# A change to a kernel

A Trainium2 kernel in raw Bass for eight cores. Each change is traced through the code before it is run; then its result is given, and at the end why.

## The inputs

From the reference program:

~~~python
kernel_name = 'mk_prb_d1_jaxref_2048_a9c745'
~~~

The reference program's inputs, by name, type and shape, before any split over the cores:

~~~text
L0_attn_x: float32 [2, 8192, 2048]
L0_attn_Wq: float32 [2048, 2048]
L0_attn_bq: float32 [2048]
L0_attn_Wk: float32 [2048, 512]
L0_attn_bk: float32 [512]
L0_attn_Wv: float32 [2048, 512]
L0_attn_bv: float32 [512]
L0_attn_Wo: float32 [2048, 2048]
L0_attn_bo: float32 [2048]
L0_ffn_wq_gate: int32 [5632, 2048]
L0_ffn_s_gate: float32 [5632]
L0_ffn_wq_up: int32 [5632, 2048]
L0_ffn_s_up: float32 [5632]
L0_ffn_wq_down: int32 [2048, 5632]
L0_ffn_s_down: float32 [2048]
~~~

## The kernel

This version passes the check below. Parts that the changes do not touch are left out, as marked.

~~~python
import contextlib
import math
import numpy as np
import concourse.bass as bass
import concourse.mybir as mybir
from concourse.bass_utils import run_bass_kernel_spmd
F32 = mybir.dt.float32
BF16 = mybir.dt.bfloat16
I32 = mybir.dt.int32
U8 = mybir.dt.uint8
AF = mybir.ActivationFunctionType
ALU = mybir.AluOpType
AX = mybir.AxisListType
T = 8192
D = 2048
OWN = 2048
NCH = 16
NHT = 44
NDT = 16
EXPS = 1.0 / math.sqrt(128.0)
# ... lines 21 to 29 stand in the diff
UBASE = [0]
for _u in range(64):
    UBASE.append(UBASE[-1] + unit_pairs(_u))
NPAIR = UBASE[64]
def pair_of(n):
    U = 0
# ... lines 36 to 38 left out
PAIRS = [pair_of(_n) for _n in range(NPAIR)]
def pair_c0(n):
    U, i = PAIRS[n]
    return 64 * max(i - 8 * (U // 16), 0)
def acc_count(n):
    U, i = PAIRS[n]
    q = U // 16
    before = UBASE[U] - max(0, U - 16)
# ... lines 47 to 49 left out
class Plan:
    def __init__(self):
        self.pe, self.act, self.dve, self.pool, self.sp = [], [], [], [], []
        self.t = 0.0
        self.bank_free = {6: None, 7: None}
        self.next_bank = 6
        self.items = []
        self.item_end = []
        self.cast_key = []
    def step(self, dur, *job):
        self.pe.append(job)
        self.t += dur
    def on(self, engine, key, *job):
# ... lines 63 to 88 stand in the diff
    p = Plan()
    used = [None] * len(ITEMS)
    def item_done(n):
        used[n] = p.t
# ... lines 93 to 112 left out
    T_end = {}
    def transposes(tau):
        for half in range(2):
# ... lines 116 to 124 stand in the diff
        ht, up = gq.pop(0)
        g_part(ht, 0, up)
# ... lines 127 to 132 left out
    for r in range(NCH):
# ... lines 134 to 142 left out
        for t4 in range(4):
# ... lines 144 to 150 left out
            for _ in range(slots[t4]):
                next_g()
        p.on(p.pool, p.t + 1.0, "vst", r)
        if 3 <= r < 15:
# ... lines 155 to 185 stand in the diff
            _, kind, x = pend.pop(0)
            b = p.next_bank
            w = p.bank_free[b]
            if kind == "L":
# ... lines 190 to 197 stand in the diff
                p.on(p.dve, p.t + 0.1, "qnev", x, b)
                if x % 4 == 3:
                    push(p.t + 1.0, "C1", x // 4)
            elif kind == "C1":
                p.step(0.2, "C1", x, b, w)
                p.bank_free[b] = ("c1", x + 1)
                p.on(p.dve, p.t + 0.1, "c1", x, b)
                push(p.t + 4.5, "C2", x)
            elif kind == "C2":
                p.step(0.1, "C2", x, b, w)
                p.bank_free[b] = ("c2", x + 1)
                p.on(p.dve, p.t + 0.1, "c2", x, b)
    def push(t, kind, x):
        pend.append((t, kind, x))
        pend.sort()
    def bg_pieces(jobs):
        for kind, q, x in jobs:
            total = {"G": 16, "U": 16, "Q": 16, "D": 44, "O": 16}[kind]
            b, w = take_bank()
            j = {"G": NHT * q + x, "U": NHT * q + x, "Q": 16 * q + x, "D": 16 * q + x,
                 "O": 16 * q + x}[kind]
            for k0 in range(0, total, 4):
                p.step(4 * MM, kind, j, b, w if k0 == 0 else None, k0, k0 + 4)
                if kind == "D" and k0 == 20:
                    item_done(ITEM_AT[("D", q, x, 0)])
                if k0 + 4 < total:
                    yield True
                    if 8 <= k0 < total - 4:
                        smalls(True)
            if kind in "GU":
                end_g(j, b, kind == "U", ITEM_AT[("G", q, x, 0)])
            elif kind == "Q":
                item_done(ITEM_AT[("Q", q, x, 0)])
                p.bank_free[b] = ("qev", j + 1)
                p.on(p.act, p.t + 0.05, "qev", j, b)
                p.on(p.dve, p.t + 1.7, "qrope", j)
                if x % 4 == 3:
                    push(p.t + 2.5, "QN", j // 4)
                if x == 15 and q < 3:
                    p.on(p.sp, p.t + 5.0, "qtab", q + 1)
            else:
                last = ITEM_AT[(kind, q, x, 1 if kind == "D" else 0)]
                item_done(last)
                m = RES_AT[(kind, q, x)]
                p.bank_free[b] = ("res", m + 1)
                p.on(p.dve, p.t + 0.1, "rev", m, b)
                p.on(p.pool, p.t + 1.0, "rst", m)
                if m + 4 < len(RES):
                    p.on(p.sp, p.t + 4.0, "res", m + 4)
            if kind == "U" and x == NHT - 1 and q < 3:
                p.on(p.sp, p.t + 0.1, "xnT", q + 1)
            yield True
        yield False
# ... lines 251 to 263 stand in the diff
        p.step(MM * (2 * 512 - 2 * c0 - (32 if i >= 8 * (U // 16) else 0)) / 512, "AV", n)
        if n % 4 == 3:
            b = n // 4
            if b + 3 < NPAIR // 4:
                p.on(p.sp, p.t + 0.2, "kv", b + 3)
        if i == unit_pairs(U) - 1:
            push(p.t + 4.0, "L", U)
# ... lines 271 to 284 stand in the diff
        att_total = sum(4 * (512 - pair_c0(n)) / 512 for n in pairs) * MM
        reserve = 24.0
        bg = bg_pieces(jobs)
# ... lines 288 to 294 stand in the diff
        b0 = bg_done
        def fill(upto):
            nonlocal more, bg_done
            while more and bg_done < upto:
# ... lines 299 to 304 stand in the diff
            p.step(dur, "S", n)
            p.on(p.act, p.t + 0.05, "exp", n)
            U, i = PAIRS[n]
# ... lines 308 to 312 left out
                p.on(p.dve, p.t + 1.5, "uend", U)
# ... lines 314 to 319 stand in the diff
        for n in range(pairs[-1] - AV_LAG + 1, pairs[-1] + 1):
            fill(bg_done + 1.0)
# ... lines 322 to 342 stand in the diff
    def dram_in(name, shape, dt=F32):
        return nc.dram_tensor(name, shape, dt, kind="ExternalInput").ap()
    x_in = dram_in("x_perm", [T, D])
# ... lines 346 to 350 left out
    wgu_in = dram_in("wgu8", [128, NHT, 4096], U8)
# ... lines 352 to 355 left out
    outT = nc.dram_tensor("outT", [D, OWN], F32, kind="ExternalOutput").ap()
# ... lines 357 to 364 stand in the diff
    def put(name, shape, dt, nbytes):
        nonlocal pos
        ap = at(name, pos, shape, dt)
        pos += (nbytes + 31) & ~31
        return ap
    xnT = put("xnT", [128, 16 * 512], BF16, 16384)
    xnT3 = xnT.rearrange("p (a c) -> p a c", a=16)
    gu_off = pos
    guT = put("guT", [128, NHT * 512], BF16, 45056)
    gu3 = guT.rearrange("p (a c) -> p a c", a=NHT)
    wbf = [put(f"wbf{i}", [128, 4096], BF16, 8192) for i in range(3)]
    kb = put("kb", [128, 512], F32, 2048)
    t1 = put("t1", [128, 512], F32, 2048)
# ... lines 378 to 382 left out
    mask_f, ident_f = cst[:, 0:128], cst[:, 128:256]
# ... lines 384 to 386 left out
    ident_bf = put("ident_bf", [128, 128], BF16, 256)
# ... lines 388 to 397 left out
    nkr = put("nkr", [128, 4], F32, 16)
# ... lines 399 to 416 stand in the diff
    own = put("own", [128, 16 * 128], BF16, 4096)
    own3 = own.rearrange("p (a c) -> p a c", a=16)
    vst = [put(f"vst{i}", [128, 2048], BF16, 4096) for i in range(2)]
    vst4 = [v.rearrange("p (g t d) -> p g t d", g=4, t=4) for v in vst]
# ... lines 421 to 432 stand in the diff
    qT = [put(f"qT{i}", [128, 512], BF16, 1024) for i in range(QR)]
    fold = put("fold", [128, 512], F32, 2048)
    qtab = put("qtab_s", [128, 1024], F32, 4096)
    feat = [put(f"feat{i}", [128, 512], BF16, 1024) for i in range(QF)]
# ... lines 437 to 439 left out
    acc3 = acc.rearrange("p (e c) -> p e c", e=2)
# ... lines 441 to 448 stand in the diff
    BK = [P[:, 512 * i: 512 * (i + 1)] for i in range(8)]
# ... lines 450 to 460 left out
        kind, q, x, half = ITEMS[n]
# ... lines 462 to 468 left out
    with contextlib.ExitStack() as stack:
        def sem(name):
            return stack.enter_context(nc.semaphore(name))
        s_cst = sem("const_ld")
        s_ini = sem("dve_init")
        s_xl = [sem(f"x_ld{i}") for i in range(4)]
# ... lines 475 to 480 left out
        s_rs = sem("rstd")
        s_nm = sem("normalized")
# ... lines 483 to 498 left out
        s_nrun = sem("k_norm_running")
# ... lines 500 to 505 stand in the diff
        s_U = sem("up_mm")
# ... lines 507 to 521 left out
        s_qr = sem("q_rope")
# ... lines 523 to 537 left out
        s_hi = sem("sum_hi")
# ... lines 539 to 546 stand in the diff
                return
            kind, count = w
            if kind == "gu":
                e.wait_ge(s_gu, count)
            elif kind == "a":
                e.wait_ge(s_a, count)
            elif kind == "qev":
                e.wait_ge(s_qsq, count)
            elif kind == "res":
# ... lines 556 to 561 stand in the diff
                e.wait_ge(s_c1, count)
            elif kind == "c2":
                e.wait_ge(s_c2, count)
        def wait_item_read(e, n):
            kind, count = item_uses(n)
            if kind == "U":
                e.wait_ge(s_U, count)
            elif kind == "Q":
                e.wait_ge(s_Q, count)
            elif kind == "O":
                e.wait_ge(s_O, count)
            elif kind == "Dh":
# ... lines 574 to 586 stand in the diff
            e.dma_start(out=cst[:], in_=cst_in[:, :]).then_inc(s_cst, 16)
            for kind, n in SP_ORDER:
                if kind == "x":
                    if n < 4:
# ... lines 591 to 600 stand in the diff
                    e.dma_start(out=wkvf[n % 4][:], in_=wkv_in[n * 128:(n + 1) * 128, :]
                                ).then_inc(s_wkl[n % 4], 16)
                elif kind == "tab":
                    if n:
                        e.wait_ge(s_krt, 4 * n)
# ... lines 606 to 619 stand in the diff
                    elif wk == "Q":
                        src, dst = wq_in[:, x], rawf[n % 3][:]
                    else:
                        src, dst = wo_in[:, x], rawf[n % 3][:]
                    e.dma_start(out=dst, in_=src).then_inc(s_wl[n % 3], 16)
# ... lines 625 to 673 left out
            for i in range(4):
                e.wait_ge(s_rst[i], 16 * (len(RES) // 4))
        def gpsimd_program(e):
# ... lines 677 to 686 stand in the diff
                                        op1=ALU.mult).then_inc(s_nw, 1)
# ... lines 688 to 697 left out
                    e.tensor_scalar(out=rstd[k][:], in0=yy[k][:], scalar1=-1.0, scalar2=None,
                                    op0=ALU.mult).then_inc(s_rs, 1)
# ... lines 700 to 709 left out
                elif kind == "own":
# ... lines 711 to 716 left out
                                  ).then_inc(s_own, 1)
# ... lines 718 to 734 stand in the diff
                    dst = z_scr if rk == "D" else outT
                    e.dma_start(out=dst[dt * 128:(dt + 1) * 128, q * 512:(q + 1) * 512],
                                in_=res[n % 4][:]).then_inc(s_rst[n % 4], 16)
            for i in range(4):
                e.wait_ge(s_rst[i], 16 * (len(RES) // 4))
        def vector_program(e):
# ... lines 741 to 743 left out
            e.tensor_scalar(out=hsg[:], in0=sgs, scalar1=0.5, scalar2=None, op0=ALU.mult)
# ... lines 745 to 766 stand in the diff
                    bn.then_inc(s_bn, 1)
                    e.wait_ge(s_bn, n + 1)
                    e.bn_aggr(out=mv[k][:], in_=st[k][:]).then_inc(s_ag, 1)
                    e.wait_ge(s_ag, n + 1)
                    e.tensor_scalar(out=hv[k][:], in0=mv[k][:, 1:2], scalar1=LN_EPS, scalar2=0.5,
                                    op0=ALU.add, op1=ALU.mult).then_inc(s_hv, 1)
# ... lines 773 to 776 left out
                    e.tensor_scalar(out=yy[k].bitcast(I32), in0=sh[k][:], scalar1=-1.0,
                                    scalar2=RSQRT_MAGIC, op0=ALU.mult,
                                    op1=ALU.add).then_inc(s_y0, 1)
# ... lines 780 to 795 left out
                elif kind == "vev":
# ... lines 797 to 800 left out
                    e.tensor_tensor(out=vst4[r % 2][:, :, t4, :],
                                    in0=BK[2 + n % 2].rearrange("p (g d) -> p g d", g=4),
                                    in1=bvb.rearrange("p (g d) -> p g d", g=4),
                                    op=ALU.add).then_inc(s_ve, 1)
                elif kind == "nev":
# ... lines 806 to 813 left out
                    if n % 4 == 3:
                        e.tensor_copy(
                            out=nkq[n // 4].rearrange("p (g r) -> p g r", g=4),
                            in_=nkr.unsqueeze(2).to_broadcast([128, 4, 4]))
# ... lines 818 to 825 stand in the diff
                                      in_=src[:, 0:1024]).then_inc(s_cA, 1)
                    else:
                        w = 2048 if wk == "G" else 1408
                        e.tensor_scalar(out=wbf[n % 3][:, 0:w], in0=src[:, 0:w],
                                        scalar1=-128.0, scalar2=None,
                                        op0=ALU.add).then_inc(s_cA, 1)
                elif kind == "a":
# ... lines 833 to 835 left out
                    e.scalar_tensor_tensor(out=aa[:], in0=tt[:], scalar=1.0, in1=BK[job[2]],
                                           op0=ALU.add, op1=ALU.mult).then_inc(s_a, 1)
                elif kind == "gu":
# ... lines 839 to 846 stand in the diff
                                           scalar=gsc[:, ht:ht + 1], in1=aa[:],
                                           op0=ALU.mult, op1=ALU.mult).then_inc(s_gu, 1)
                elif kind == "qrope":
# ... lines 850 to 852 left out
                    if n:
# ... lines 854 to 859 stand in the diff
                    e.tensor_tensor(out=t2[64:128, :], in0=kb[0:64, :],
# ... lines 861 to 868 stand in the diff
                        e.wait_ge(s_S, UBASE[n - QR + 1])
                    e.tensor_tensor(out=qT[n % QR][:], in0=t1[:], in1=t2[:],
                                    op=ALU.add).then_inc(s_qr, 1)
# ... lines 872 to 930 left out
                elif kind == "acc":
# ... lines 932 to 949 left out
                    else:
                        e.tensor_tensor(out=acc3[:, :, c0:512], in0=acc3[:, :, c0:512],
                                        in1=pb3[n % 4][:, :, c0:512],
                                        op=ALU.add).then_inc(s_acc, 1)
                elif kind == "uend":
                    e.wait_ge(s_acc, acc_count(UBASE[n + 1] - 1))
                    e.tensor_tensor(out=fold[:], in0=acc[:, 0:512], in1=acc[:, 512:1024],
                                    op=ALU.add).then_inc(s_fold, 1)
# ... lines 958 to 962 left out
                    e.tensor_tensor(out=lo[:], in0=fold[:], in1=hi[:],
# ... lines 964 to 980 stand in the diff
                    if rk == "D":
                        e.wait_ge(s_D, 16 * q + dt + 1)
                        e.scalar_tensor_tensor(out=res[n % 4][:], in0=BK[job[2]],
                                               scalar=sds[:, dt:dt + 1], in1=res[n % 4][:],
                                               op0=ALU.mult, op1=ALU.add).then_inc(s_rev, 1)
                    else:
                        e.wait_ge(s_O, 16 * q + dt + 1)
                        e.scalar_tensor_tensor(out=res[n % 4][:], in0=BK[job[2]],
                                               scalar=bos[:, dt:dt + 1], in1=res[n % 4][:],
                                               op0=ALU.add, op1=ALU.add).then_inc(s_rev, 1)
        def scalar_program(e):
            e.wait_ge(s_ini, 2)
# ... lines 993 to 1005 stand in the diff
                    if tau < 4:
                        dst = xnT3[:, 8 * half:8 * half + 8, tau * 128:(tau + 1) * 128]
                    else:
                        r, jj = (tau - 4) // 4, (tau - 4) % 4
                        dst = xc3[:, 8 * half:8 * half + 8, jj * 128:(jj + 1) * 128]
                        if r == 0:
                            e.wait_ge(s_nm, 4)
# ... lines 1013 to 1018 left out
                elif kind == "wkvc":
                    e.wait_ge(s_wkl[n % 4], 16 * (n // 4 + 1))
                    e.copy(out=wkv3[:, n, :], in_=wkvf[n % 4][:]).then_inc(s_wkc, 1)
                elif kind == "kev":
# ... lines 1023 to 1027 left out
                    e.activation(out=kb[:], in_=bank, func=AF.Identity,
                                 bias=bks[:, g:g + 1]).then_inc(s_kb, 1)
                    if r:
                        e.wait_ge(s_N, r)
                    e.activation(out=sq[g][:], in_=bank, func=AF.Square,
                                 bias=bks[:, g:g + 1]).then_inc(s_ksq, 1)
# ... lines 1034 to 1041 stand in the diff
                               in_=src[:, 1024:2048]).then_inc(s_cB, 1)
                    else:
                        a, w = (2048, 4096) if wk == "G" else (1408, 2816)
                        e.activation(out=wbf[n % 3][:, a:w], in_=src[:, a:w],
                                     func=AF.Identity, bias=n128[:]).then_inc(s_cB, 1)
                elif kind == "tanh":
                    ht = n % NHT
# ... lines 1049 to 1051 left out
                    e.activation(out=tt[:], in_=BK[job[2]], func=AF.Tanh,
                                 scale=hsg[:, ht:ht + 1]).then_inc(s_tanh, 1)
# ... lines 1054 to 1087 left out
        def tensor_program(e):
            for job in PE_ORDER:
# ... lines 1090 to 1140 left out
                elif kind in "GU":
                    q, ht = n // NHT, n % NHT
                    _, _, b, w, k0, k1 = job
                    it = ITEM_AT[("G", q, ht, 0)]
# ... lines 1145 to 1158 stand in the diff
                                       lhsT=wbf[it % 3][:, wo_ + dt * 128:wo_ + (dt + 1) * 128],
# ... lines 1160 to 1162 left out
                elif kind == "Q":
                    q, h = n // 16, n % 16
                    _, _, b, w, k0, k1 = job
# ... lines 1166 to 1173 stand in the diff
                        qmm = e.matmul(out=BK[b], lhsT=wbf[it % 3][:, dt * 128:(dt + 1) * 128],
# ... lines 1175 to 1177 left out
                elif kind == "D":
                    q, dt = n // 16, n % 16
                    _, _, b, w, k0, k1 = job
                    if k0 == 0:
                        wait_bank(e, w)
                        if dt == 0:
                            e.wait_ge(s_gu, NHT * (q + 1))
                    for ht in range(k0, k1):
# ... lines 1186 to 1193 stand in the diff
                            dmm.then_inc(s_Dh, 1)
                        elif ht == 43:
                            dmm.then_inc(s_D, 1)
                elif kind == "O":
                    q, dt = n // 16, n % 16
                    _, _, b, w, k0, k1 = job
# ... lines 1200 to 1207 stand in the diff
                        omm = e.matmul(out=BK[b], lhsT=wbf[it % 3][:, ft * 128:(ft + 1) * 128],
                                       rhs=feat[(16 * q + ft) % QF][:], start=(ft == 0),
# ... lines 1210 to 1212 left out
                elif kind == "QN":
                    _, _, b, w = job
# ... lines 1215 to 1277 left out
                elif kind == "L":
                    _, _, b, w = job
                    wait_bank(e, w)
                    e.wait_ge(s_lo, n + 1)
                    for t4 in range(4):
                        e.matmul(out=BK[b][:, t4:t4 + 1], lhsT=hi[:, t4 * 128:(t4 + 1) * 128],
                                 rhs=ones_bf[:, 0:1], start=True, stop=False)
                        lmm = e.matmul(out=BK[b][:, t4:t4 + 1],
# ... lines 1286 to 1291 stand in the diff
        blk.vector(vector_program)
# ... lines 1293 to 1314 left out
    wk = np.asarray(L0_attn_Wk, dtype=np.float32)
# ... lines 1316 to 1374 left out
~~~

## The check

Each version is built for the chip and then run in the instruction-level simulator with its race detector on. The run must end, and the outputs must be finite and agree with the reference within bounds. A version can fail by a data race, a semaphore race, a deadlock, NaN or inf, wrong values, a read of memory that it has not written, or a refusal by the build. The simulator fills memory that was never written with NaN and refuses most reads of bytes that still belong to an earlier tile.

## Change 1, to the kernel above

~~~diff
--- before.py
+++ after.py
@@ -21,9 +21,9 @@
 LN_EPS = 1e-5
 RSQRT_MAGIC = float(0x5F3759DF - 0x400000)
 NPRE = 10
-NPOST = 6
+NPOST = 16
 QR = 18
-QF = 17
+QF = 20
 MM = 0.222
 def unit_pairs(U):
     return 8 * (U // 16) + 8
@@ -63,26 +63,60 @@
         engine.append((key, len(engine), job))
     def sorted(self, engine):
         return [job for _, _, job in sorted(engine, key=lambda x: (x[0], x[1]))]
+def late_jobs():
+    gs = [(k, 0, ht) for ht in range(NHT) for k in ("G", "U")][2 * NHT - NPOST:]
+    qs = [("Q", 0, h) for h in range(16)]
+    jobs = []
+    for k in range(16):
+        jobs.append(gs[k])
+        jobs.append(qs[k])
+    return jobs
+def quarter_jobs(q):
+    jobs = []
+    gs = [(k, q, ht) for ht in range(NHT) for k in ("G", "U")]
+    if q:
+        for dt in range(NDT):
+            jobs += [("O", q - 1, dt), gs[dt]]
+        jobs += gs[NDT:]
+    qs = [("Q", q + 1, h) for h in range(16)] if q < 3 else []
+    for dt in range(NDT):
+        jobs.append(("D", q, dt))
+        if dt < 13:
+            jobs += qs[dt:dt + 1]
+        elif dt == 13:
+            jobs += qs[13:]
+    return jobs
 def weight_items():
-    items = [("G", 0, ht, 0) for ht in range(NHT)]
-    items += [("Q", 0, h, 0) for h in range(16)]
+    def items_of(jobs):
+        found = []
+        for kind, q, x in jobs:
+            if kind == "D":
+                found += [("D", q, x, 0), ("D", q, x, 1)]
+            elif kind != "U":
+                found.append((kind, q, x, 0))
+        return found
+    first = [(k, 0, ht) for ht in range(NHT) for k in ("G", "U")][:2 * NHT - NPOST]
+    items = items_of(first) + items_of(late_jobs())
     for q in range(4):
-        if q:
-            items += [("O", q - 1, dt, 0) for dt in range(NDT)]
-            items += [("G", q, ht, 0) for ht in range(NHT)]
-        for dt in range(NDT):
-            if dt == 13 and q < 3:
-                items += [("Q", q + 1, h, 0) for h in range(16)]
-            items += [("D", q, dt, half) for half in range(2)]
-    items += [("O", 3, dt, 0) for dt in range(NDT)]
-    return items
+        items += items_of(quarter_jobs(q))
+    return items + [("O", 3, dt, 0) for dt in range(NDT)]
 ITEMS = weight_items()
 ITEM_AT = {it: n for n, it in enumerate(ITEMS)}
+NEARLY = (2 * NHT - NPOST) // 2
+def plain(n):
+    kind, q, _, _ = ITEMS[n]
+    return kind in "QO" and q > 0
+def copied(n):
+    kind, q, _, _ = ITEMS[n]
+    return kind in "QO" and q == 0
+NCAST = [0]
+NCOPY = [0]
+for _n in range(len(ITEMS)):
+    NCAST.append(NCAST[-1] + (0 if plain(_n) else 1))
+    NCOPY.append(NCOPY[-1] + (1 if copied(_n) else 0))
 RES = []
 for _q in range(4):
-    if _q:
-        RES += [("O", _q - 1, _dt) for _dt in range(NDT)]
-    RES += [("D", _q, _dt) for _dt in range(NDT)]
+    RES += [job for job in quarter_jobs(_q) if job[0] in "DO"]
 RES += [("O", 3, _dt) for _dt in range(NDT)]
 RES_AT = {it: m for m, it in enumerate(RES)}
 def make_plan():
@@ -116,9 +150,8 @@
             p.step(8 * 0.06, "T", tau, half)
             p.on(p.act, p.t + 0.1, "te", 2 * tau + half)
         T_end[tau] = p.t
-    p.t = 14.0
     for tau in range(4):
-        p.t = 14.0 + 3.5 * tau
+        p.t = 17.5 + 4.2 * tau
         transposes(tau)
     gq = [(ht, up) for ht in range(NHT) for up in (0, 1)]
     def next_g():
@@ -155,31 +188,24 @@
             p.on(p.pool, p.t + 1.2, "own", r + 1)
         if r + 1 < NCH:
             p.on(p.sp, p.t - 24.0, "tab", r + 1)
-    p.on(p.sp, 10.0, "tab", 0)
+    p.on(p.sp, 41.0, "tab", 0)
     kv_end = p.t
-    while gq:
-        next_g()
     norm_key = {}
     for tau in range(68):
         norm_key[tau] = max(T_end[tau] - 6.0, T_end[tau - 2] + 0.3 if tau >= 2 else 0.0)
         if tau < 4:
             norm_key[tau] = T_end[tau] - 1.5
+    for tau in range(68):
         nk = norm_key[tau]
+        before = norm_key.get(tau - (4 if tau < 7 else 3), -20.0)
+        sk = 7.5 + 3.9 * tau if tau < 4 else max(nk - 13.0, before + 8.0)
+        p.on(p.dve, sk, "stat", tau)
+        p.on(p.pool, sk + 3.8, "newt", tau)
         p.on(p.act, nk, "norm", tau)
-        p.on(p.pool, nk - 3.0, "newt", tau)
-        p.on(p.dve, nk - 6.4, "stat", tau)
-        if tau < 4:
-            p.on(p.sp, -10.0 + 0.1 * tau, "x", tau)
-        else:
-            p.on(p.sp, norm_key[tau - 4 if tau < 6 else tau - 2] + 0.2, "x", tau)
+        p.on(p.sp, -10.0 + 0.1 * tau if tau < 4 else before + 0.2, "x", tau)
     for i in range(16):
-        p.on(p.sp, 1.0 + 0.5 * i if i < 4 else 15.0 + 1.5 * i, "wkvl", i)
-        p.on(p.act, 13.0 + 1.5 * i, "wkvc", i)
-    state = {"U": 0}
-    def small_q_norm(j4, wait_bank):
-        p.step(1.0, "QN", j4, wait_bank[0], wait_bank[1])
-        p.bank_free[wait_bank[0]] = ("qn", j4 + 1)
-        p.on(p.dve, p.t + 0.1, "qnev", j4, wait_bank[0])
+        p.on(p.sp, 13.0 + 1.8 * i, "wkvl", i)
+        p.on(p.act, 33.0 + 2.0 * i, "wkvc", i)
     pend = []
     def smalls(in_job):
         while pend and pend[0][0] <= p.t:
@@ -190,8 +216,16 @@
                 p.step(0.5, "L", x, b, w)
                 p.bank_free[b] = ("rec", x + 1)
                 p.on(p.dve, p.t + 0.1, "rec", x, b)
-                p.on(p.pool, p.t + 1.0, "rR", x)
-                p.on(p.dve, p.t + 8.0, "feat", x)
+                push(p.t + 1.6, "RT", x)
+            elif kind == "RT":
+                p.step(0.2, "RT", x, b, w)
+                p.bank_free[b] = ("rT", x + 1)
+                p.on(p.dve, p.t + 0.1, "rTe", x, b)
+                push(p.t + 0.9, "RB", x)
+            elif kind == "RB":
+                p.step(0.4, "RB", x, b, w)
+                p.bank_free[b] = ("ft", x + 1)
+                p.on(p.dve, p.t + 0.1, "feat", x, b)
             elif kind == "QN":
                 p.step(1.0, "QN", x, b, w)
                 p.bank_free[b] = ("qn", x + 1)
@@ -251,13 +285,10 @@
     for m in range(4):
         p.on(p.sp, kv_end + 8.0 + 0.1 * m, "res", m)
     p.on(p.sp, kv_end + 4.0, "qtab", 0)
-    g = bg_pieces([("Q", 0, h) for h in range(16)])
+    g = bg_pieces(late_jobs())
     while next(g):
         pass
-    p.on(p.sp, p.t + 1.0, "xnT", 1)
     AV_LAG = 2
-    done_av = {"n": 0}
-    kv_need = []
     def attention_av(n):
         U, i = PAIRS[n]
         c0 = pair_c0(n)
@@ -271,14 +302,7 @@
     for b in range(3):
         p.on(p.sp, kv_end + 6.0 + 0.1 * b, "kv", b)
     for q in range(4):
-        jobs = []
-        if q:
-            jobs += [("O", q - 1, dt) for dt in range(NDT)]
-            jobs += [(k, q, ht) for ht in range(NHT) for k in ("G", "U")]
-        for dt in range(NDT):
-            if dt == 13 and q < 3:
-                jobs += [("Q", q + 1, h) for h in range(16)]
-            jobs.append(("D", q, dt))
+        jobs = quarter_jobs(q)
         cost = {"G": 16, "U": 16, "Q": 16, "D": 44, "O": 16}
         total = sum(cost[k] for k, _, _ in jobs) * MM
         pairs = range(UBASE[16 * q], UBASE[16 * q + 16])
@@ -288,7 +312,7 @@
         more = True
         bg_done, att_done = 0.0, 0.0
         if q == 0:
-            while bg_done < 14.0 and more:
+            while (bg_done < 14.0 or pend) and more:
                 t0 = p.t
                 more = next(bg)
                 bg_done += p.t - t0
@@ -299,6 +323,14 @@
                 t0 = p.t
                 more = next(bg)
                 bg_done += p.t - t0
+        def spread_unit(U):
+            nonlocal more
+            while any(kind in ("L", "RT", "RB") and x <= U for _, kind, x in pend):
+                if more:
+                    fill(bg_done + 0.1)
+                else:
+                    p.t = max(p.t, pend[0][0])
+                    smalls(False)
         for n in pairs:
             c0 = pair_c0(n)
             dur = 2 * (512 - c0) / 512 * MM
@@ -314,6 +346,8 @@
             att_done += dur
             fill(b0 + (total - b0 - reserve) * att_done / att_total)
             if n - AV_LAG >= pairs[0]:
+                if PAIRS[n - AV_LAG][1] == 0:
+                    spread_unit(PAIRS[n - AV_LAG][0] - 2)
                 attention_av(n - AV_LAG)
             att_done += dur
             fill(b0 + (total - b0 - reserve) * att_done / att_total)
@@ -322,21 +356,28 @@
             attention_av(n)
         while more:
             more = next(bg)
-    while pend:
-        p.t = max(p.t, pend[0][0])
-        smalls(False)
+        while pend:
+            p.t = max(p.t, pend[0][0])
+            smalls(False)
     bg = bg_pieces([("O", 3, dt) for dt in range(NDT)])
     while next(bg):
         pass
+    cast = {}
     for n, it in enumerate(ITEMS):
-        key = used[n - 3] + 0.15 if n >= 3 else 4.0 + 0.1 * n
-        p.on(p.dve, key, "cA", n)
-        p.on(p.act, key, "cB", n)
+        cast[n] = used[n - 3] + 0.15 if n >= 3 else 21.5 + 2.0 * n
+        if not plain(n):
+            p.on(p.dve, cast[n], "cA", n)
+            p.on(p.act, cast[n], "cB", n)
+        if copied(n):
+            p.on(p.pool, cast[n] + 2.0, "cp", n)
         if n < 3:
             p.on(p.sp, -5.0 + 0.1 * n, "w", n)
+        elif plain(n):
+            p.on(p.sp, cast[n], "w", n)
+        elif NEARLY <= n < NEARLY + 3:
+            p.on(p.sp, max(cast[n - 3] + 2.2, T_end[67] + 1.0), "w", n)
         else:
-            prev = used[n - 6] + 0.15 if n >= 6 else 4.0 + 0.1 * (n - 3)
-            p.on(p.sp, prev + 2.2, "w", n)
+            p.on(p.sp, cast[n - 3] + 2.2, "w", n)
     return p
 def build_program():
     nc = bass.Bass("TRN2", target_bir_lowering=False)
@@ -357,8 +398,9 @@
     kt_scr = nc.dram_tensor("kt_scr", [4, 128, T], BF16, kind="Internal").ap()
     v_scr = nc.dram_tensor("v_scr", [128, 4, 64 * 128], BF16, kind="Internal").ap()
     xo_scr = nc.dram_tensor("xo_scr", [3, 128, 16, 512], BF16, kind="Internal").ap()
+    wq_scr = nc.dram_tensor("wq_scr", [128, 16, 2048], BF16, kind="Internal").ap()
+    wo_scr = nc.dram_tensor("wo_scr", [128, 16, 2048], BF16, kind="Internal").ap()
     z_scr = nc.dram_tensor("z_scr", [D, OWN], F32, kind="Internal").ap()
-    rs_scr = nc.dram_tensor("rs_scr", [2, 512], F32, kind="Internal").ap()
     def at(name, off, shape, dt):
         return nc.alloc_sbuf_tensor_at(name, shape, dt, offset=off).ap()
     pos = 16896
@@ -399,18 +441,19 @@
     nkt = put("nkt", [128, 4], F32, 16)
     cm = put("cm", [16, 2], F32, 8)
     cc = [put(f"cc{i}", [16, 1], F32, 4) for i in range(6)]
+    sel = put("sel", [8, 512], BF16, 1024)
     dg = put("dg", [16, 16], BF16, 32)
-    st = [put(f"st{i}", [128, 24], F32, 96) for i in range(2)]
-    mv = [put(f"mv{i}", [128, 2], F32, 8) for i in range(2)]
-    hv = [put(f"hv{i}", [128, 1], F32, 4) for i in range(2)]
-    sh = [put(f"sh{i}", [128, 1], I32, 4) for i in range(2)]
-    yy = [put(f"yy{i}", [128, 1], F32, 4) for i in range(2)]
-    yb = [put(f"yb{i}", [128, 1], F32, 4) for i in range(2)]
-    rstd = [put(f"rstd{i}", [128, 1], F32, 4) for i in range(2)]
-    nmr = [put(f"nmr{i}", [128, 1], F32, 4) for i in range(2)]
+    mv = [put(f"mv{i}", [128, 2], F32, 8) for i in range(3)]
+    hv = [put(f"hv{i}", [128, 1], F32, 4) for i in range(3)]
+    sh = [put(f"sh{i}", [128, 1], I32, 4) for i in range(3)]
+    yy = [put(f"yy{i}", [128, 1], F32, 4) for i in range(3)]
+    yb = [put(f"yb{i}", [128, 1], F32, 4) for i in range(3)]
+    rstd = [put(f"rstd{i}", [128, 1], F32, 4) for i in range(3)]
+    nmr = [put(f"nmr{i}", [128, 1], F32, 4) for i in range(3)]
     pos = (pos + 63) & ~63
     phase = pos
     xb = [put(f"xb{i}", [128, D], F32, 8192) for i in range(2)]
+    xb.append(at("xb2", gu_off + 36 * 1024, [128, D], F32))
     xnb = [put(f"xnb{i}", [128, D], BF16, 4096) for i in range(2)]
     raw0 = [put(f"raw0_{i}", [128, 4096], U8, 4096) for i in range(3)]
     tab = put("tab", [128, 1024], F32, 4096)
@@ -421,12 +464,17 @@
     kout = [put(f"kout{i}", [128, 512], BF16, 1024) for i in range(2)]
     wkv = put("wkv_s", [128, 16 * 1024], BF16, 32768)
     wkv3 = wkv.rearrange("p (a c) -> p a c", a=16)
+    st = [put(f"st{i}", [128, 24], F32, 96) for i in range(3)]
     xc_off = pos
     xc = put("xc", [128, 16 * 512], BF16, 16384)
     xc3 = xc.rearrange("p (a c) -> p a c", a=16)
     assert pos <= 229344, pos
-    xs = xb + [at(f"xs{i}", xc_off + 8192 * i, [128, D], F32) for i in range(2)]
-    wkvf = [at(f"wkvf{i}", gu_off + 28 * 1024 + 4096 * i, [128, 1024], F32) for i in range(4)]
+    xs = xb + [at("xs3", xc_off, [128, D], F32)]
+    wkvf = [at(f"wkvf{i}", gu_off + 20 * 1024 + 4096 * i, [128, 1024], F32) for i in range(4)]
+    def x_slot(tau):
+        return tau if tau < 4 else (tau - 4) % 3
+    def x_loads(tau):
+        return 1 if tau < 4 else (tau - 4) // 3 + 2
     pos = phase
     raw = [put(f"raw{i}", [128, 8192], U8, 8192) for i in range(3)]
     rawf = [r.bitcast(F32) for r in raw]
@@ -441,8 +489,9 @@
     kvb = [put(f"kvb{i}", [128, 2048], BF16, 4096) for i in range(3)]
     hi = put("hi", [128, 512], BF16, 1024)
     lo = put("lo", [128, 512], BF16, 1024)
-    r4 = [put(f"r4_{i}", [128, 4], F32, 16) for i in range(2)]
-    rb = [put(f"rb{i}", [128, 512], F32, 2048) for i in range(2)]
+    r4 = put("r4", [128, 4], F32, 16)
+    r8 = put("r8", [128, 8], BF16, 16)
+    rT = put("rT", [8, 128], BF16, 256)
     res = [put(f"res{i}", [128, 512], F32, 2048) for i in range(4)]
     assert pos <= 229344, pos
     P = nc.alloc_psum_tensor("P", [128, 4096], F32).ap()
@@ -500,6 +549,7 @@
         s_own = sem("own_copied")
         s_ost = sem("own_store")
         s_wl = [sem(f"w_ld{i}") for i in range(3)]
+        s_cp = [sem(f"w_copy{i}") for i in range(3)]
         s_cA = sem("w_cast_dve")
         s_cB = sem("w_cast_act")
         s_G = sem("gate_mm")
@@ -539,8 +589,12 @@
         s_lo = sem("sum_lo")
         s_L = sem("l_mm")
         s_rec = sem("l_recip")
-        s_rst4 = [sem(f"r4_store{i}") for i in range(2)]
-        s_rbl = [sem(f"rb_ld{i}") for i in range(2)]
+        s_rh = sem("l_recip_hi")
+        s_r8 = sem("l_recip_split")
+        s_RT = sem("l_recip_turn_mm")
+        s_rTe = sem("l_recip_turned")
+        s_RB = sem("l_recip_spread_mm")
+        s_rb = sem("l_recip_copied")
         s_ft = sem("feat")
         def wait_bank(e, w):
             if w is None:
@@ -556,6 +610,10 @@
                 e.wait_ge(s_rev, count)
             elif kind == "rec":
                 e.wait_ge(s_rec, count)
+            elif kind == "rT":
+                e.wait_ge(s_rTe, count)
+            elif kind == "ft":
+                e.wait_ge(s_ft, count)
             elif kind == "qn":
                 e.wait_ge(s_qn, count)
             elif kind == "c1":
@@ -574,13 +632,28 @@
                 e.wait_ge(s_Dh, count)
             else:
                 e.wait_ge(s_D, count)
+        def wait_copy(e, n):
+            e.wait_ge(s_cp[n % 3], 16 * sum(1 for m in range(n % 3, n + 1, 3) if copied(m)))
+        def wait_item_free(e, n):
+            if n >= 3:
+                wait_item_read(e, n - 3)
+                if copied(n - 3):
+                    wait_copy(e, n - 3)
+        def wait_item_there(e, n, casts):
+            if plain(n):
+                e.wait_ge(s_wl[n % 3], 16 * (n // 3 + 1))
+            else:
+                if "A" in casts:
+                    e.wait_ge(s_cA, NCAST[n + 1])
+                if "B" in casts:
+                    e.wait_ge(s_cB, NCAST[n + 1])
         NMASK = [0]
         for n in range(NPAIR):
             U, i = PAIRS[n]
             NMASK.append(NMASK[-1] + (1 if i >= 8 * (U // 16) else 0))
         def raw_view(n):
             kind = ITEMS[n][0]
-            if n < NHT:
+            if n < NEARLY:
                 return raw0[n % 3]
             return rawf[n % 3] if kind in "QO" else raw[n % 3]
         def sync_program(e):
@@ -591,10 +664,10 @@
                         e.dma_start(out=xs[n][:], in_=x_q0[n * 128:(n + 1) * 128, :]
                                     ).then_inc(s_xl[n], 16)
                     else:
-                        e.wait_ge(s_nm, n - 3 if n < 6 else n - 1)
+                        e.wait_ge(s_nm, n - 3 if n < 7 else n - 2)
                         j = n - 4
-                        e.dma_start(out=xb[n % 2][:], in_=x_in[j * 128:(j + 1) * 128, :]
-                                    ).then_inc(s_xl[n % 2], 16)
+                        e.dma_start(out=xs[x_slot(n)][:], in_=x_in[j * 128:(j + 1) * 128, :]
+                                    ).then_inc(s_xl[x_slot(n)], 16)
                 elif kind == "wkvl":
                     if n >= 4:
                         e.wait_ge(s_wkc, n - 3)
@@ -606,14 +679,20 @@
                     e.dma_start(out=tab[:], in_=ktab_in[:, n]).then_inc(s_tab, 16)
                 elif kind == "w":
                     wk, q, x, half = ITEMS[n]
+                    if plain(n):
+                        wait_item_free(e, n)
+                        wait_copy(e, ITEM_AT[(wk, 0, x, 0)])
+                        src = (wq_scr if wk == "Q" else wo_scr)[:, x]
+                        e.dma_start(out=wbf[n % 3][:, 0:2048], in_=src).then_inc(s_wl[n % 3], 16)
+                        continue
                     if n >= 3:
-                        e.wait_ge(s_cA, n - 2)
-                        e.wait_ge(s_cB, n - 2)
-                    if NHT <= n < NHT + 3:
+                        e.wait_ge(s_cA, NCAST[n - 2])
+                        e.wait_ge(s_cB, NCAST[n - 2])
+                    if NEARLY <= n < NEARLY + 3:
                         e.wait_ge(s_nm, 68)
                         e.wait_ge(s_T, 136)
                     if wk == "G":
-                        src, dst = wgu_in[:, x], (raw0 if n < NHT else raw)[n % 3][:, 0:4096]
+                        src, dst = wgu_in[:, x], (raw0 if n < NEARLY else raw)[n % 3][:, 0:4096]
                     elif wk == "D":
                         src = wd_in[:, x, half * 2816:(half + 1) * 2816]
                         dst = raw[n % 3][:, 0:2816]
@@ -677,10 +756,10 @@
             nw = 0
             for kind, n in POOL_ORDER:
                 if kind == "newt":
-                    k = n % 2
+                    k = n % 3
                     e.wait_ge(s_y0, n + 1)
-                    if n >= 2:
-                        e.wait_ge(s_nm, n - 1)
+                    if n >= 3:
+                        e.wait_ge(s_nm, n - 2)
                     for it in range(3):
                         e.tensor_scalar(out=yb[k][:], in0=yy[k][:], scalar1=yy[k][:],
                                         scalar2=hv[k][:], op0=ALU.mult,
@@ -718,17 +797,12 @@
                     e.wait_ge(s_own, n - 3)
                     e.dma_start(out=xo_scr[q - 1][:, :, j * 128:(j + 1) * 128],
                                 in_=own3[:, :, :]).then_inc(s_ost, 16)
-                elif kind == "rR":
-                    k = n % 2
-                    e.wait_ge(s_rec, n + 1)
-                    e.dma_start(out=rs_scr[k].rearrange("(t p) -> p t", p=128),
-                                in_=r4[k][:], allow_slow_non_contiguous=True
-                                ).then_inc(s_rst4[k], 16)
-                    e.wait_ge(s_rst4[k], 16 * (n // 2 + 1))
-                    if n >= 2:
-                        e.wait_ge(s_ft, n - 1)
-                    e.dma_start(out=rb[k][:], in_=rs_scr[k].partition_broadcast(128)
-                                ).then_inc(s_rbl[k], 16)
+                elif kind == "cp":
+                    wk, q, x, half = ITEMS[n]
+                    e.wait_ge(s_cA, NCAST[n + 1])
+                    e.wait_ge(s_cB, NCAST[n + 1])
+                    e.dma_start(out=(wq_scr if wk == "Q" else wo_scr)[:, x],
+                                in_=wbf[n % 3][:, 0:2048]).then_inc(s_cp[n % 3], 16)
                 elif kind == "rst":
                     rk, q, dt = RES[n]
                     e.wait_ge(s_rev, n + 1)
@@ -745,22 +819,25 @@
             e.memset(ones_bf[:], 1.0)
             e.memset(neg16[:], -1.0)
             e.memset(nkr[:], 0.0)
+            e.tensor_tensor(out=sel.rearrange("k (t m) -> k t m", t=4),
+                            in0=ident_f[0:8, 0:4].unsqueeze(2).to_broadcast([8, 4, 128]),
+                            in1=ident_f[0:8, 4:8].unsqueeze(2).to_broadcast([8, 4, 128]),
+                            op=ALU.add)
             e.memset(n128[:], -128.0).then_inc(s_ini, 1)
             e.wait_ge(s_ini, 1)
             e.tensor_tensor(out=gsc[:], in0=hsg[:], in1=sus, op=ALU.mult).then_inc(s_ini, 1)
             e.wait_ge(s_ini, 2)
-            krt = 0
+            ropes, feats = 0, 0
             cn = 0
             for job in DVE_ORDER:
                 kind, n = job[0], job[1]
                 if kind == "stat":
-                    k = n % 2
-                    src = xs[n] if n < 4 else xb[n % 2]
-                    sl = n if n < 4 else n % 2
-                    e.wait_ge(s_xl[sl], 16 if n < 4 else 16 * ((n - 4) // 2 + 2))
-                    if n >= 2:
-                        e.wait_ge(s_rs, n - 1)
-                        e.wait_ge(s_nm, n - 1)
+                    k = n % 3
+                    src = xs[x_slot(n)]
+                    e.wait_ge(s_xl[x_slot(n)], 16 * x_loads(n))
+                    if n >= 3:
+                        e.wait_ge(s_rs, n - 2)
+                        e.wait_ge(s_nm, n - 2)
                     for c in range(4):
                         bn = e.bn_stats(out=st[k][:, 6 * c:6 * c + 6],
                                         in_=src[:, 512 * c:512 * (c + 1)])
@@ -818,8 +895,7 @@
                 elif kind == "cA":
                     wk, q, x, half = ITEMS[n]
                     e.wait_ge(s_wl[n % 3], 16 * (n // 3 + 1))
-                    if n >= 3:
-                        wait_item_read(e, n - 3)
+                    wait_item_free(e, n)
                     src = raw_view(n)
                     if wk in "QO":
                         e.tensor_copy(out=wbf[n % 3][:, 0:1024],
@@ -839,8 +915,10 @@
                     q, ht = n // NHT, n % NHT
                     e.wait_ge(s_U, n + 1)
                     e.wait_ge(s_a, n + 1)
-                    if n == 28:
+                    if n == 20:
                         e.wait_ge(s_wkc, 16)
+                    if n == 36:
+                        e.wait_ge(s_nm, 68)
                     if q and ht == 0:
                         e.wait_ge(s_D, 16 * q)
                     e.scalar_tensor_tensor(out=gu3[:, ht, :], in0=BK[job[2]],
@@ -854,6 +932,9 @@
                         e.wait_ge(s_qr, n)
                     else:
                         e.wait_ge(s_kr, 64)
+                    if feats:
+                        e.wait_ge(s_ft, feats)
+                    ropes = n + 1
                     e.tensor_tensor(out=t1[:], in0=kb[:], in1=qtab[:, 0:512], op=ALU.mult)
                     e.tensor_tensor(out=t2[0:64, :], in0=kb[64:128, :],
                                     in1=qtab[64:128, 512:1024], op=ALU.mult)
@@ -861,8 +942,8 @@
                                     in1=qtab[0:64, 512:1024], op=ALU.mult).then_inc(s_qrt, 1)
                     e.wait_ge(s_qrt, n + 1)
                     if n == 0:
-                        e.wait_ge(s_cA, NHT)
-                        e.wait_ge(s_cB, NHT)
+                        e.wait_ge(s_cA, NEARLY)
+                        e.wait_ge(s_cB, NEARLY)
                         e.wait_ge(s_krt, 64)
                         e.wait_ge(s_ost, 192)
                     if n >= QR:
@@ -964,17 +1045,33 @@
                                     op=ALU.subtract).then_inc(s_lo, 1)
                 elif kind == "rec":
                     e.wait_ge(s_L, n + 1)
-                    if n >= 2:
-                        e.wait_ge(s_rst4[n % 2], 16 * (n // 2))
-                    e.reciprocal(out=r4[n % 2][:], in_=BK[job[2]][:, 0:4]).then_inc(s_rec, 1)
+                    e.reciprocal(out=r4[:], in_=BK[job[2]][:, 0:4]).then_inc(s_rec, 1)
+                    e.wait_ge(s_rec, n + 1)
+                    if n:
+                        e.wait_ge(s_RT, n)
+                    e.tensor_copy(out=r8[:, 0:4], in_=r4[:]).then_inc(s_rh, 1)
+                    e.wait_ge(s_rh, n + 1)
+                    e.tensor_tensor(out=r8[:, 4:8], in0=r4[:], in1=r8[:, 0:4],
+                                    op=ALU.subtract).then_inc(s_r8, 1)
+                elif kind == "rTe":
+                    e.wait_ge(s_RT, n + 1)
+                    if n:
+                        e.wait_ge(s_RB, n)
+                    e.tensor_copy(out=rT[:], in_=BK[job[2]][0:8, 0:128]).then_inc(s_rTe, 1)
                 elif kind == "feat":
                     U = n
-                    e.wait_ge(s_rbl[n % 2], 16 * (n // 2 + 1))
+                    e.wait_ge(s_RB, n + 1)
+                    e.wait_ge(s_qr, ropes)
+                    if n:
+                        e.wait_ge(s_ft, n)
+                    e.tensor_copy(out=t1[:], in_=BK[job[2]]).then_inc(s_rb, 1)
+                    e.wait_ge(s_rb, n + 1)
                     e.wait_ge(s_av, UBASE[U + 1])
                     if U >= QF:
                         e.wait_ge(s_O, 16 * ((U - QF) // 16 + 1))
-                    e.tensor_tensor(out=feat[U % QF][:], in0=BK[4 + U % 2], in1=rb[n % 2][:],
+                    e.tensor_tensor(out=feat[U % QF][:], in0=BK[4 + U % 2], in1=t1[:],
                                     op=ALU.mult).then_inc(s_ft, 1)
+                    feats = n + 1
                 elif kind == "rev":
                     rk, q, dt = RES[n]
                     e.wait_ge(s_rl[n % 4], 16 * (n // 4 + 1))
@@ -993,13 +1090,12 @@
             for job in ACT_ORDER:
                 kind, n = job[0], job[1]
                 if kind == "norm":
-                    k = n % 2
-                    src = xs[n] if n < 4 else xb[n % 2]
+                    k = n % 3
                     e.wait_ge(s_rs, n + 1)
                     if n >= 2:
                         e.wait_ge(s_T, 2 * (n - 1))
-                    e.activation(out=xnb[k][:], in_=src[:], func=AF.Identity, scale=rstd[k][:],
-                                 bias=nmr[k][:]).then_inc(s_nm, 1)
+                    e.activation(out=xnb[n % 2][:], in_=xs[x_slot(n)][:], func=AF.Identity,
+                                 scale=rstd[k][:], bias=nmr[k][:]).then_inc(s_nm, 1)
                 elif kind == "te":
                     tau, half = n // 2, n % 2
                     e.wait_ge(s_T, n + 1)
@@ -1034,8 +1130,7 @@
                 elif kind == "cB":
                     wk, q, x, half = ITEMS[n]
                     e.wait_ge(s_wl[n % 3], 16 * (n // 3 + 1))
-                    if n >= 3:
-                        wait_item_read(e, n - 3)
+                    wait_item_free(e, n)
                     src = raw_view(n)
                     if wk in "QO":
                         e.copy(out=wbf[n % 3][:, 1024:2048],
@@ -1145,14 +1240,14 @@
                     if k0 == 0:
                         wait_bank(e, w)
                         if kind == "G":
-                            e.wait_ge(s_cA, it + 1)
+                            wait_item_there(e, it, "A")
                             if ht == 0:
                                 if q == 0:
                                     e.wait_ge(s_te, 8)
                                 else:
                                     e.wait_ge(s_xnl, 16 * q)
                         else:
-                            e.wait_ge(s_cB, it + 1)
+                            wait_item_there(e, it, "B")
                     wo_ = 2048 if kind == "U" else 0
                     for dt in range(k0, k1):
                         gmm = e.matmul(out=BK[b],
@@ -1166,8 +1261,7 @@
                     it = ITEM_AT[("Q", q, h, 0)]
                     if k0 == 0:
                         wait_bank(e, w)
-                        e.wait_ge(s_cA, it + 1)
-                        e.wait_ge(s_cB, it + 1)
+                        wait_item_there(e, it, "AB")
                         if h == 0 and q:
                             e.wait_ge(s_xnl, 16 * q)
                     for dt in range(k0, k1):
@@ -1186,8 +1280,7 @@
                         it = ITEM_AT[("D", q, dt, ht // 22)]
                         hh = ht % 22
                         if hh == 0:
-                            e.wait_ge(s_cA, it + 1)
-                            e.wait_ge(s_cB, it + 1)
+                            wait_item_there(e, it, "AB")
                         dmm = e.matmul(out=BK[b], lhsT=wbf[it % 3][:, hh * 128:(hh + 1) * 128],
                                        rhs=gu3[:, ht, :], start=(ht == 0), stop=(ht == 43))
                         if ht == 21:
@@ -1200,8 +1293,7 @@
                     it = ITEM_AT[("O", q, dt, 0)]
                     if k0 == 0:
                         wait_bank(e, w)
-                        e.wait_ge(s_cA, it + 1)
-                        e.wait_ge(s_cB, it + 1)
+                        wait_item_there(e, it, "AB")
                         if dt == 0:
                             e.wait_ge(s_ft, 16 * (q + 1))
                     for ft in range(k0, k1):
@@ -1286,6 +1378,21 @@
                                        lhsT=lo[:, t4 * 128:(t4 + 1) * 128],
                                        rhs=ones_bf[:, 0:1], start=False, stop=True)
                     lmm.then_inc(s_L, 1)
+                elif kind == "RT":
+                    _, _, b, w = job
+                    wait_bank(e, w)
+                    e.wait_ge(s_r8, n + 1)
+                    e.matmul(out=BK[b][0:8, 0:128], lhsT=r8[:], rhs=ident_bf[:], start=True,
+                             stop=True).then_inc(s_RT, 1)
+                elif kind == "RB":
+                    _, _, b, w = job
+                    wait_bank(e, w)
+                    e.wait_ge(s_rTe, n + 1)
+                    for t4 in range(4):
+                        bmm = e.matmul(out=BK[b][:, t4 * 128:(t4 + 1) * 128],
+                                       lhsT=sel[:, t4 * 128:(t4 + 1) * 128], rhs=rT[:],
+                                       start=True, stop=True)
+                    bmm.then_inc(s_RB, 1)
         blk = stack.enter_context(nc.Block())
         blk.sync(sync_program)
         blk.gpsimd(gpsimd_program)
~~~

### Trace

1. The diff, in order.
- Constants: `NPOST` 6→16, `QF` 17→20.
- `late_jobs`, `quarter_jobs` and `weight_items` rebuild `ITEMS`. `plain`, `copied`, `NCAST`, `NCOPY` and `NEARLY` are new, and `RES` follows the new order.
- Plan: transposes from 17.5, new keys for `stat`/`newt`/`x`/`wkvl`/`wkvc`; `while gq: next_g()` and the explicit `xnT` 1 go.
- `smalls`: the DRAM trip `rR` becomes PE jobs `RT` and `RB` in banks 6/7. `spread_unit` and a per-quarter drain of `pend` are new.
- DRAM: `wq_scr`, `wo_scr` in, `rs_scr` out.
- SBUF: `sel`, three-deep `mv`…`nmr` and `st`, `xb2` inside `guT`, `wkvf` at 20 KiB of `guT`, `r4`/`r8`/`rT` in place of `rb`.
- Semaphores: `s_cp[3]` and the reciprocal chain in; `s_rst4`, `s_rbl` out. New helpers `wait_copy`, `wait_item_free`, `wait_item_there`.
- The engine programs follow: SP `w` gets a plain branch, Pool gets `cp`, DVE gets `rec`/`rTe`/`feat`, PE gets `RT`/`RB`.

2. x slots. tau 4, 5, 6 take slots 0, 1, 2 after tau 0, 1, 2, and wait for `s_nm` 1, 2, 3. tau 7 takes slot 0 after tau 4 and waits for 5 (`n - 2`). tau 67 takes slot 0 after 64 and waits for 65. `x_loads` gives 2 for tau 4 and 3 for tau 7, matching the increments. `stat` waits `s_rs` and `s_nm` at `n - 2`, which frees `k = n % 3`. These counts close.

3. Aliases in `guT`. Each ht is 1024 bytes. `wkvf` covers 20–36 KiB, ht 20 to 35, gated by `if n == 20: e.wait_ge(s_wkc, 16)`. `xb2` covers 36–44 KiB, ht 36 to 43, gated by `if n == 36: e.wait_ge(s_nm, 68)`. Both close.

4. Reciprocal chain. `r8` is [128, 8], high and low parts. `RT` yields `r8.T` as [8, 128] in `BK[b][0:8, 0:128]`. `sel[k, t*128+m]` is 1 where k is t or t+4, so `RB` puts hi+lo of row t4 on every partition. The four `start=True` writes use disjoint columns and none accumulates later, so clearing bits over the bank, as the Trainium skill's page on PSUM describes, costs nothing. WAR: `r8` waits `s_RT`, `rT` waits `s_RB`, `t1` is held by `s_qr`/`s_ft`. `feat` has one PSUM input. `sel` is written by DVE ahead of the whole chain. It closes.

5. Could `feat` wait on an O that PE issues later? U=20 waits `s_O` 16. In quarter 1 all O(0) lie in the first 32 jobs, 32·16·0.222 = 114 µs of background. By the end of unit 20 about 5/16 of 558 µs, some 174 µs, has been placed. No cycle there. `qrope` 18 waits `s_S` 8 and comes at about 40 µs of background, after unit 0 has been placed.

6. `xnT` 1 is now keyed after U(0,43), while Q(0,15) still reads `xnT`. Its SP waits are left out, so nothing is concluded.

7. Weight items. `ITEMS` has 36 early G, then 8 G and 16 Q: 60. Quarter 0 begins n=60 D0a, 61 D0b, 62 Q(1,0), 63 D1a, and so on. For dt up to 12 the period is 3, so every plain Q lies at n%3 = 2. dt 12 is 96, 97, 98. dt 13 is 99, 100, then Q(1,13..15) = 101, 102, 103, then D14a = 104, D14b = 105, D15a = 106.

8. Semaphore `s_wl[n % 3]`: every item, plain or not, adds 16. PE's wait for plain 101 is `e.wait_ge(s_wl[n % 3], 16 * (n // 3 + 1))` = `s_wl[2] >= 544`. Item 104 shares `s_wl[2]` and raises it to 560. Is the DMA of 104 ordered after the landing of 101?

9. Item 104 is not plain. Its SP waits are `e.wait_ge(s_cA, NCAST[n - 2])` and the same on `s_cB`, meaning all casts among items 0..101. In a run without plain items that includes a cast of n-3, which itself waited for the load of n-3. Item 101 has no cast, so the last one counted is item 100. `cA`(100) waits for `s_wl[1]` and, through `wait_item_free`, for the read of item 97. Neither says anything of load 101.

10. Could SP order supply it? `w`(101) has key `cast[101]` = used[98]+0.15 and `w`(104) has `cast[101] + 2.2`. `w`(102) has used[99]+0.15, and used[99] is 24 matmuls (5.3 µs) after used[98], so it comes after `w`(104). SP issues 101 and, shortly after, 104. Issue order is not completion order: the Trainium skill's DMA page says completion is not FIFO per issuing engine, and that two DMAs in flight on one semaphore can let a wait for 16·(k+1) pass before DMA k has landed. Item 101 is read by Q(1,13) only after D13, so no earlier PE event proves its landing either. Any `kv` or `res` load falling between concerns earlier attention or output work, and not 101's landing.

11. The reverse transition closes. A plain item following a non-plain n-3 runs `wait_item_free`, which waits for n-3 to be read, hence cast, hence landed. Plain after plain closes the same way. Only plain → non-plain in one slot is open; it appears first at 101→104, then at 102→105 and 103→106, and returns in later quarters, first after Q(2,13..15).

12. Copies: `wait_copy` counts copied items of that slot, `wait_item_free` holds the next writer, and plain loads wait for the scratch write. These close.

13. Forecast. The fault is `s_wl[2]` taking increments from item 104 while PE's wait for 101 may still be open. The missing order is in the code on every schedule, and the race detector is expected to report it at that wait. Stale weights would be the consequence of the same gap. A deadlock from the new keys cannot be excluded, since the slot lines are left out, but nothing printed shows one.

Verdict before the run: it fails with a semaphore race (chance of passing: 10 in 100).

### Result

The version failed with a data race.

~~~text
RaceCondition: Single-core race (core 0)
READ(wbf0_45) without proper synchronization with prior op WRITE(wbf0_45) which is DVE instruction #1028, but this READ is only synchronized with DVE instructions through #1027.
Prior Instruction I-6851 : DVE TensorScalarPtr out=[dt.bfloat16@wbf0_45_set:[[4096, 128], [1, 2048]]] in=[dt.uint8@raw0_128_set:[[8192, 128], [1, 2048]], -128] op0=AluOpType.add reverse0=False op1=AluOpType.bypass reverse1=False apply_transpose=False is_tensor_scalar_addr=False is_scalar_tensor_tensor=False is_tensor_tensor_scan=False negate_second_output=False  update:S[w_cast_dve]++1
Current Instruction I-31867 :  PE Matmult out=[dt.float32@P_set+3072:[[4096, 128], [1, 512]]] in=[dt.bfloat16@xnT_43_set:[[8192, 128], [1, 512]], dt.bfloat16@wbf0_45_set:[[4096, 128], [1, 128]]] start_tensor_calc=True stop_tensor_calc=False tile_size=(128, 128) tile_position=(0, 0) 
~~~

## Trying a fix

PE reads `wbf0` for a gate while only DVE #1027 is ordered before it; DVE #1028 is that gate's cast. Its input has row step 8192, so it is `raw[0]`, and the item is at least `NEARLY` = 36. Late jobs run G36, Q0, U36, Q1, G37. Item 36 is done after U36, item 37 (Q0) earlier, so `cast[40] < cast[39]`. The casts are sorted 40, 39, and `s_cA >= NCAST[40]` = 40 passes on item 40's cast. `late_jobs` set this off; items 60 and 61 swap likewise, as do O/G items in quarter 1. Counts need casts in item order on DVE and ACT, so the shared keys are made monotone. Steps 8 to 10's open `s_wl` increment is mended too: SP waits for a plain predecessor's landing.

~~~diff
--- before.py
+++ after.py
@@ -365,5 +365,5 @@
     cast = {}
     for n, it in enumerate(ITEMS):
-        cast[n] = used[n - 3] + 0.15 if n >= 3 else 21.5 + 2.0 * n
+        cast[n] = max(used[n - 3] + 0.15, cast[n - 1]) if n >= 3 else 21.5 + 2.0 * n
         if not plain(n):
             p.on(p.dve, cast[n], "cA", n)
@@ -689,4 +689,6 @@
                         e.wait_ge(s_cA, NCAST[n - 2])
                         e.wait_ge(s_cB, NCAST[n - 2])
+                        if plain(n - 3):
+                            e.wait_ge(s_wl[n % 3], 16 * (n // 3))
                     if NEARLY <= n < NEARLY + 3:
                         e.wait_ge(s_nm, 68)
~~~

Equal keys keep insertion order, so every cast count names the items it is meant to cover. Items are listed by first use, so an ordered cast waits only for earlier PE reads. The new SP wait concerns a load that SP has already issued: for 104 it is `16 * 34` = 544, exactly the count PE expects for 101. Neither should deadlock. The remaining risk is a later fault in left-out waits, such as those of `xnT`, `kv` or `res` over moved buffers. Chance of passing: 72 in 100.

The patched version passed the check.

The run confirms a build with ordered casts and the added `s_wl` wait; it was not run on a chip. The patch cures both gaps, though neither hunk was tested alone. It gives up casting item 40 before 39 and overlapping loads 101 and 104; cast counts kept per slot could mend the first elsewhere. "waits only for earlier PE reads" is false: `cA` also waits for its load, and `wait_item_free` for the Pool copy.

## Why change 1 failed

The deciding rule is the code's own count: `wait_item_there` names a cast by a running total, and a total covers item n's cast only if that cast is among the first `NCAST[n + 1]` that DVE runs. For every item to be covered, the casts must run in item order. The Trainium skill's overview says engines run in parallel and unsynchronized, so a chip could multiply by half-cast weights too. The old kernel put no other item's job between a G job and its U job, so its casts ran in order.

The trace in hindsight. Step 7 numbered items 36 to 59 ("8 G and 16 Q: 60") without asking in which order they are used up. Step 9 read `NCAST[n - 2]` as "all casts among items 0..101" without checking the cast order. That reading holds at 104, where items are used up in order, but no step examined `wait_item_there`'s `NCAST[n + 1]` against the sort key around items 39 to 61. Step 9's general sentence, that in a run without plain items the count includes a cast of n-3, is false at item 42: `s_cA >= NCAST[40]` = 40 can pass on item 40's cast while item 39 is still uncast. The printed `late_jobs`, the `ITEM_AT[("G", q, x, 0)]` passed to `end_g` and `cast[n] = used[n - 3] + 0.15` pointed to it. The body of `end_g` is left out, so that it marks a G item used up only after its U job is read from the call and agrees with the message.

Step 13 named a quarter-0 gap as the fault, although the late jobs precede it, so its verdict of a semaphore race was also the wrong kind: the run reported a data race on `wbf0`. The gap of steps 8 to 10, two loads counted on `s_wl[2]`, recounts correctly: 101 needs 16·34 = 544, and nothing printed in the failing version holds 104's load until 101 has landed. No run reported it. The patched version closes it with SP's wait for the plain predecessor's load.

To carry over. When a change interleaves jobs and a wait uses a running total of casts, sort the producer's jobs by their key for a few items around the interleave, and check that the increments that each wait counts still include the one of the item it means.
